# A change to a kernel

A Trainium2 kernel in Tile. Each change is traced through the code before it is run; then its result is given, and at the end why.

## The inputs

From the reference program:

~~~python
kernel_name = 'mk_adaln_d1_jaxref_r4_04c994'
~~~

The reference program's inputs, by name, type and shape:

~~~text
L0_attn_hidden_states: float32 [4, 512, 512]
L0_attn_Wq: float32 [512, 384]
L0_attn_Wk: float32 [512, 384]
L0_attn_Wv: float32 [512, 768]
L0_attn_Wa: float32 [512, 6]
L0_attn_Wb: float32 [512, 6]
L0_attn_Wg: float32 [512, 768]
L0_attn_Wo: float32 [768, 512]
L0_attn_conv_wq: float32 [384, 4]
L0_attn_conv_wk: float32 [384, 4]
L0_attn_conv_wv: float32 [768, 4]
L0_attn_A_log: float32 [6]
L0_attn_dt_bias: float32 [6]
L0_attn_norm_weight: float32 [128]
L0_ffn_w_gate: float32 [2048, 512]
L0_ffn_w_up: float32 [2048, 512]
L0_ffn_w_down: float32 [512, 2048]
L0_c: float32 [4, 512]
L0_wmod: float32 [512, 3072]
~~~

## The kernel

This version passes the check below. Lines that stand in the diff are not repeated here, as marked.

~~~python
from contextlib import ExitStack
import concourse.bass as bass
import concourse.tile as tile
from concourse import mybir
from concourse.masks import make_identity
from concourse._compat import with_exitstack
F32 = mybir.dt.float32
AF = mybir.ActivationFunctionType
ALU = mybir.AluOpType
AX = mybir.AxisListType
PSUM = bass.MemoryType.PSUM
DRAM = bass.MemoryType.DRAM
P = 128
B, T, D = 4, 512, 512
H, DK, DV = 6, 64, 128
FF = 2048
NT = T // P
C = 64
NC = T // C
S = 32
# ... lines 21 to 26 stand in the diff
FAR = -30000.0
NEVER = -3.0e38
@with_exitstack
def adaln_block(
    ctx: ExitStack,
    tc: tile.TileContext,
    x: bass.AP,
    w_q: bass.AP,
    w_k: bass.AP,
    w_v: bass.AP,
    w_ab: bass.AP,
    w_g: bass.AP,
    w_o: bass.AP,
    conv_q: bass.AP,
    conv_k: bass.AP,
    conv_v: bass.AP,
    a_log: bass.AP,
    dt_bias: bass.AP,
    norm_weight: bass.AP,
    w_gate_t: bass.AP,
    w_up_t: bass.AP,
    w_down_t: bass.AP,
    c_t: bass.AP,
    w_mod: bass.AP,
    out: bass.AP,
):
    nc = tc.nc
# ... lines 54 to 60 stand in the diff
    ident = const.tile([P, P], F32, name="ident")
    make_identity(nc, ident)
    eps = const.tile([P, 1], F32, name="eps")
# ... lines 64 to 77 stand in the diff
    pool.memset(blk[C:P, C:P], 1.0)
    upto = wpool.tile([P, P], F32, name="upto")
    pool.affine_select(
        out=upto, in_=blk, pattern=[[1, P]], compare_op=ALU.is_ge, fill=0.0, base=0,
        channel_multiplier=-1,
    )
    start = wpool.tile([P, NC, C + 1], F32, name="start")
    pool.memset(start, NEVER)
    for par in range(2):
        v = start[par * C : (par + 1) * C, par::2, 1:]
        pool.memset(v, 0.0)
        pool.affine_select(
# ... lines 90 to 96 stand in the diff
                t[lo : lo + C, :, 1, :], ident[lo : lo + C, None, lo : lo + C].broadcast_to([C, NT, C])
            )
    kpad = stat.tile([P, 2, NC, C], F32, name="kpad")
    pool.memset(kpad, 0.0)
    qpad = stat.tile([P, 2, NC + 1, C], F32, name="qpad")
    pool.memset(qpad, 0.0)
    for u in range(2):
        us = slice(u * C, (u + 1) * C)
        pool.tensor_copy(qpad[us, u, NC, :], ident[us, us])
    inv_t = [stat.tile([P, NC, 2, C], F32, name=f"inv_t{i}") for i in range(2)]
    for t in inv_t:
        pool.memset(t, 0.0)
    t11 = stat.tile([P, NC, 2, S], F32, name="t11")
    t22 = stat.tile([P, NC, 2, S], F32, name="t22")
    pool.memset(t11, 0.0)
    pool.memset(t22, 0.0)
    xs_ = stat.tile([P, NC, 2, C], F32, name="xs_")
    pool.memset(xs_, 0.0)
    for par in range(2):
        r0 = par * C + S
        pool.tensor_copy(
            xs_[r0 : r0 + S, :, par, S:], ident[r0 : r0 + S, None, r0 : r0 + S].broadcast_to([S, NC, S])
        )
    sc8 = [stat.tile([P, H, NC], F32, name=f"sc8_{i}") for i in range(2)]
    y8 = [stat.tile([P, H, NC], F32, name=f"y8_{i}") for i in range(2)]
    for i in range(2):
        pool.memset(sc8[i], 1.0)
        pool.memset(y8[i], 0.0)
    gd = [dr.tile([H, NC, C + 1], F32, name=f"gd{i}", bufs=1) for i in range(2)]
    yd = [dr.tile([H, NC, C], F32, name=f"yd{i}", bufs=1) for i in range(2)]
    far = stat.tile([H, NC, 1], F32, name="far")
    pool.memset(far, FAR)
    for t in gd:
# ... lines 130 to 136 stand in the diff
            pt = pm[:, : KD * B].rearrange("p (t b) -> p t b", b=B)
            for t in range(KD):
                for k in range(KD):
                    pe.matmul(
                        pt[:, t, :], wm[:, k, t * P : (t + 1) * P], sc_t[:, k, :],
                        start=(k == 0), stop=(k == KD - 1),
                    )
            vec.tensor_scalar_add(mod_t[:, MOD[j]], pt, 1.0 if j in (1, 4) else 0.0)
            return
        for k in range(KD):
            pe.matmul(pm[:B, :], sc_t[:, k, :], wm[:, k, :], start=(k == 0), stop=(k == KD - 1))
        val = w2.tile([P, D], F32, tag="acc", bufs=3, name=f"val{j}")[:B]
        vec.tensor_copy(val, pm[:B, :])
        mag = w2.tile([P, D], F32, tag="tmp", bufs=2, name=f"mag{j}")[:B]
        vec.scalar_tensor_tensor(mag, val, -1.0, val, ALU.mult, ALU.max)
        vec.tensor_scalar(val, val, 0.0, 2.0, ALU.is_ge, ALU.mult)
        vec.tensor_scalar_add(val, val, -1.0)
        vec.scalar_tensor_tensor(mag, mag, 0.25, val, ALU.max, ALU.mult)
        sp.dma_start(gate_d[j // 3], mag)
    modulation(1)
    modulation(0)
    def load(pool_, src, n, name, **kw):
        t = pool_.tile([P, KD, n], F32, name=name, **kw)
        sp.dma_start(t, src.rearrange("(k p) f -> p k f", p=P))
        return t
# ... lines 162 to 174 stand in the diff
        sp.dma_start(cw[nm], src.rearrange("(n p) i -> p n i", p=P))
    neg_a = wpool.tile([P, H], F32, name="neg_a")
    sp.dma_start(neg_a, a_log.partition_broadcast(P))
    act.activation(neg_a, neg_a, AF.Exp)
    pool.tensor_scalar(neg_a, neg_a, -1.0, None, ALU.mult)
    dtb = wpool.tile([P, H], F32, name="dtb")
# ... lines 181 to 219 stand in the diff
                pe.matmul(
                    pv[:, c, :], ht[:, k, c * P : (c + 1) * P], wab[:, k, :],
                    start=(k == 0), stop=(k == KD - 1),
                )
        def small(nm):
            return w2.tile([P, H, NT], F32, tag=nm, bufs=1, name=f"{nm}{b}")
        z, e, t, t2, s, beta = (small(n) for n in ("z", "e", "t", "t2", "s", "beta"))
        gy = w2.tile([P, 2, H, NT], F32, tag="gy", bufs=1, name=f"gy{b}")
        g, y = gy[:, 0], gy[:, 1]
        vec.tensor_tensor(
            z, pv[:, :, 0:H].rearrange("p c h -> p h c"),
            dtb[:, :, None].broadcast_to([P, H, NT]), ALU.add,
        )
        act.activation(beta, pv[:, :, H : 2 * H].rearrange("p c h -> p h c"), AF.Exp, scale=-1.0)
        vec.tensor_scalar_add(beta, beta, 1.0)
        vec.reciprocal(beta, beta)
        vec.scalar_tensor_tensor(e, z, -1.0, z, ALU.mult, ALU.max)
        act.activation(e, e, AF.Exp, scale=-1.0)
        vec.tensor_scalar_add(t, e, 2.0)
        vec.reciprocal(t, t)
        vec.tensor_mul(t, t, e)
        vec.tensor_mul(t2, t, t)
        vec.tensor_scalar_mul(s, t2, 1.0 / 17.0)
        for n in (15.0, 13.0, 11.0, 9.0, 7.0, 5.0, 3.0):
            vec.scalar_tensor_tensor(s, s, 1.0 / n, t2, ALU.add, ALU.mult)
        vec.scalar_tensor_tensor(s, s, 1.0, t, ALU.add, ALU.mult)
        vec.tensor_scalar_max(z, z, 0.0)
        vec.scalar_tensor_tensor(s, s, 2.0, z, ALU.mult, ALU.add)
        vec.tensor_tensor(g, s, neg_a[:, :, None].broadcast_to([P, H, NT]), ALU.mult)
# ... lines 249 to 255 stand in the diff
            for par in range(2):
                r = slice(par * C, (par + 1) * C)
                pool.tensor_scalar(dst[r, :, par::2], src[r], f, None, ALU.mult)
        pgt = ps.tile([P, 512], F32, tag="tr", bufs=1, name=f"pgt{b}")
        pe.transpose(pgt[: 2 * n, :P], gyf, ident)
        gyt = w2.tile([2 * n, P], F32, tag="gyt", bufs=1, name=f"gyt{b}")
        act.copy(gyt, pgt[: 2 * n, :P])
        sp.dma_start(
            gd[b % 2].rearrange("h (c a) i -> (h c) a i", a=2)[:, :, 1:],
            gyt[:n].rearrange("p (a i) -> p a i", a=2),
        )
        sp.dma_start(yd[b % 2].rearrange("h (c a) i -> (h c) (a i)", a=2), gyt[n:])
    def conv_silu(w, col, taps, tcol, ht, nm):
        pp = ps.tile([P, T], F32, tag="mm", name=f"pp_{nm}")
        for k in range(KD):
            pe.matmul(
                pp, w[:, k, col * P : (col + 1) * P], ht[:, k, :], start=(k == 0), stop=(k == KD - 1)
            )
        acc = w2.tile([P, T], F32, tag="acc", bufs=3, name=f"acc_{nm}")
        act.activation(acc, pp, AF.Copy, scale=taps[:, tcol, TAPS - 1 : TAPS])
        for i in range(1, TAPS):
            vec.scalar_tensor_tensor(
                acc[:, i:], pp[:, : T - i], taps[:, tcol, TAPS - 1 - i : TAPS - i], acc[:, i:],
                ALU.mult, ALU.add,
            )
        act.activation(acc, acc, AF.Silu)
        return acc
# ... lines 283 to 289 stand in the diff
        return sq
    ex, at = {}, {}
# ... lines 292 to 302 stand in the diff
                ef, ef, start.rearrange("p c i -> p (c i)"), FAR, ALU.add, ALU.max
            )
            act.activation(ef, ef, AF.Exp)
            pool.tensor_tensor(
                e[:, :, 1:], e[:, :, 1:], sc8[b % 2][:, h, :, None].broadcast_to([P, NC, C]), ALU.mult
            )
            ex[b, h] = e
        yield
        r = unit_norm(kt, 1.0, f"k{n}")
        kf = k_[:, :, 0::2, :]
        vec.tensor_mul(
            kf, kt.rearrange("p (c a i) -> p c a i", a=2, i=C), r.rearrange("p (c a i) -> p c a i", a=2, i=C)
        )
        for u in range(2):
# ... lines 317 to 328 stand in the diff
                    start=True, stop=True,
                )
            vec.tensor_tensor(
                a[:, u * NT : (u + 1) * NT].rearrange("p g a i -> p (g a) i"),
                pa.rearrange("p c (a i) -> p (c a) i", a=2), ex[b, 2 * p + u][:, :, 1:], ALU.mult,
            )
        half = H * NT * 4 // NP
        for r in range(4):
            rows = slice(r * S, (r + 1) * S)
            sp.dma_start(
                ad[b][p * half : (p + 1) * half].rearrange("(g r) j i -> r j g i", r=4)[r],
                a[rows, :, r // 2, (r % 2) * S : (r % 2 + 1) * S],
            )
# ... lines 342 to 350 stand in the diff
        yield
        for j in range(1, S - 1):
            m = S - 1 - j
            v = tmp[:, : m * j].rearrange("p (i c) -> p i c", c=j)
            vec.tensor_tensor(
                v, pm[:, j, j + 1 :, None].broadcast_to([n, m, j]),
                t[:, j : j + 1, :j].broadcast_to([n, m, j]), ALU.mult,
            )
            vec.tensor_add(t[:, j + 1 :, :j], t[:, j + 1 :, :j], v)
            if j % 5 == 0:
                yield
        vec.tensor_copy(pm, t.rearrange("p i c -> p c i"))
        td[b] = dr.tile([n, S, S], F32, tag="td", name=f"td{b}")
        ttd[b] = dr.tile([n, S, S], F32, tag="ttd", name=f"ttd{b}")
        sp.dma_start(td[b], t)
# ... lines 366 to 390 stand in the diff
            h = 2 * p + u
            for par in range(2):
                sp.dma_start(
# ... lines 394 to 400 stand in the diff
            us = slice(u * C, (u + 1) * C)
            eng = vec if u == 0 else pool
            eng.tensor_mul(
                qpad[us, u, :NC, :], qt[us].rearrange("p (c i) -> p c i", i=C),
                r[us].rearrange("p (c i) -> p c i", i=C),
            )
        yield
        vts = []
        for u in range(2):
            vts.append(conv_silu(wv, u, cw["v"], 2 * p + u, ht, f"v{n}_{u}"))
            yield
        rs = []
        for half in range(2):
            rt = w2.tile([P, 2, 2, 2, DV], F32, tag="r", bufs=3, name=f"r{n}_{half}")
            pvt = ps.tile([P, 2, 2, P], F32, tag="tr", bufs=1, name=f"pvt{n}_{half}")
            for u in range(2):
                for c in range(2):
                    cs = slice((2 * half + c) * P, (2 * half + c + 1) * P)
                    pe.transpose(pvt[:, u, c, :], vts[u][:, cs], ident)
            for par in range(2):
                rows = slice(par * C, (par + 1) * C)
                act.activation(
                    rt[rows, :, par].rearrange("p c u v -> p u c v"), pvt[rows], AF.Copy, scale=-1.0
                )
            if half == 0:
                pool.memset(rt[C:P, 0, 0], 0.0)
            rs.append(rt)
        yield
        ls, yk = {}, {}
        for u in range(2):
# ... lines 431 to 442 stand in the diff
                    l[:, :, 1:3, :], pcr[:, :, :, 0, :],
                    e[:, cs, 1:].rearrange("p (c a) i -> p c a i", a=2), ALU.mult,
                )
                vec.tensor_tensor(
                    l[:, :, 0:4:3, :], pcr[:, :, :, 1, :],
                    e[:, cs, C : C + 1].rearrange("p (c a) i -> p c a i", a=2).broadcast_to([P, 2, 2, C]),
                    ALU.mult,
                )
                y = w2.tile([P, 4, C], F32, tag="yk", bufs=4, name=f"yk{n}_{u}_{half}")
                vec.tensor_tensor(
                    y, pc[:, :, 1, :], y8[b % 2][:, h, cs, None].broadcast_to([P, 4, C]), ALU.mult
                )
                ls[u, half], yk[u, half] = l, y
            yield
        sg = w2.tile([P, 2, T], F32, tag="sg", bufs=1, name=f"sg{n}")
        for u in range(2):
            pg = ps.tile([P, T], F32, tag="mm", name=f"pg{n}_{u}")
            for k in range(KD):
                pe.matmul(
                    pg, wg[:, k, u * DV : (u + 1) * DV], ht[:, k, :], start=(k == 0), stop=(k == KD - 1)
                )
            act.activation(sg[:, u, :], pg, AF.Silu)
            yield
        it = inv_t[(NP * b + p) % 2]
        third = H * NT * 4 // NP
        tb, ttb = (
            t[b][p * third : (p + 1) * third].rearrange("(g r) i c -> r i g c", r=4) for t in (td, ttd)
        )
        for par in range(2):
            r0 = par * C
# ... lines 473 to 490 stand in the diff
                    pw[:, c], yk[u, half][:, 2 * i : 2 * i + 2, :], it[:, u * NT + c],
                    start=True, stop=True,
                )
            gs = slice(u * NT, (u + 1) * NT)
            vec.tensor_copy(it[C:P, gs, 0, :], pw[0:C, :, 0, :])
            act.copy(it[0:C, gs, 1, :], pw[C:P, :, 1, :])
        yield
        return dict(b=b, p=p, r=rs, l=ls, it=it, sg=sg)
    def scan(st, ot):
        b, p = st["b"], st["p"]
        n = f"{b}_{p}"
        rs, it = st["r"], st["it"]
        for half in range(2):
            o = w2.tile([P, 2, 2, DV], F32, tag="o", bufs=2, name=f"o{n}_{half}")
            for i in range(4):
                c = 4 * half + i
                t, par = divmod(i, 2)
# ... lines 508 to 518 stand in the diff
                        start=True, stop=True,
                    )
                if c < NC - 1:
                    nh, ni = divmod(c + 1, 4)
# ... lines 523 to 529 stand in the diff
            vec.tensor_reduce(ms, osq, AX.X, ALU.add)
            act.activation(ms, ms, AF.Sqrt, scale=1.0 / DV, bias=eps)
            vec.reciprocal(ms, ms)
            pool.tensor_tensor(of, of, ms[:, :, None].broadcast_to([P, 4, DV]), ALU.mult)
            pot = ps.tile([P, 2, 2, P], F32, tag="tr", bufs=1, name=f"pot{n}_{half}")
            for u in range(2):
                for t in range(2):
                    pe.transpose(pot[:, u, t, :], o[:, t, u, :], ident)
            hs = slice(half * 2 * P, (half + 1) * 2 * P)
            vec.scalar_tensor_tensor(
                ot[:, 2 * p : 2 * p + 2, hs], pot.rearrange("p u t v -> p u (t v)"), nw,
                st["sg"][:, :, hs], ALU.mult, ALU.mult,
# ... lines 542 to 662 stand in the diff
    import concourse.bacc as bacc
    from concourse.bass_utils import run_bass_kernel_spmd
    a = {k: np.asarray(v) for k, v in inputs.items()}
    laid_out = [
        ("x", a[_PRE + "hidden_states"]),
        ("w_q", a[_PRE + "Wq"]),
        ("w_k", a[_PRE + "Wk"]),
        ("w_v", a[_PRE + "Wv"]),
        ("w_ab", np.concatenate([a[_PRE + "Wa"], a[_PRE + "Wb"]], axis=1)),
        ("w_g", a[_PRE + "Wg"]),
        ("w_o", a[_PRE + "Wo"]),
        ("conv_q", a[_PRE + "conv_wq"]),
        ("conv_k", a[_PRE + "conv_wk"]),
        ("conv_v", a[_PRE + "conv_wv"]),
        ("a_log", a[_PRE + "A_log"]),
        ("dt_bias", a[_PRE + "dt_bias"]),
        ("norm_weight", a[_PRE + "norm_weight"]),
        ("w_gate_t", a["L0_ffn_w_gate"].T),
        ("w_up_t", a["L0_ffn_w_up"].T),
        ("w_down_t", a["L0_ffn_w_down"].T),
        ("c_t", a["L0_c"].T),
        ("w_mod", a["L0_wmod"]),
    ]
    nc = bacc.Bacc("TRN2", target_bir_lowering=False, num_devices=1)
    arrays, args = {}, []
    for name, v in laid_out:
        v = np.ascontiguousarray(v)
        arrays[f"in_{name}_dram"] = v
        args.append(
            nc.dram_tensor(f"in_{name}_dram", v.shape, mybir.dt.from_np(v.dtype), kind="ExternalInput").ap()
        )
    out = nc.dram_tensor("out_dram", (B, T, D), F32, kind="ExternalOutput").ap()
    with tile.TileContext(nc) as tc:
        adaln_block(tc, *args, out)
    r = run_bass_kernel_spmd(nc, [arrays], core_ids=[0])
    return r.results[0]["out_dram"]
~~~

## The check

Each version is built for the chip and then run in the instruction-level simulator with its race detector on. The run must end, and the outputs must be finite and agree with the reference within bounds. A version can fail by a data race, a semaphore race, a deadlock, NaN or inf, wrong values, a read of memory that it has not written, or a refusal by the build. The simulator fills memory that was never written with NaN and refuses most reads of bytes that still belong to an earlier tile. Tile gives a tile its slot at its first write; tiles of one tag take their slots in the order in which the code first writes them, while other ready work may be reordered; a deadlock over slots is found when the kernel is built.

## Change 1, to the kernel above

~~~diff
--- before.py
+++ after.py
@@ -21,6 +21,7 @@
 KD = D // P
 NP = H // 2
 NF = FF // P
+NQ = 4
 TAPS = 4
 EPS = 1e-5
 G_FLOOR = -1000.0
@@ -54,7 +55,6 @@
     vec, act, pool, pe, sp = nc.vector, nc.scalar, nc.gpsimd, nc.tensor, nc.sync
     const = ctx.enter_context(tc.tile_pool(name="const", bufs=1))
     dram = ctx.enter_context(tc.tile_pool(name="dram", bufs=1, space=DRAM))
-    xmid = [dram.tile([T, D], F32, name=f"xmid{b}") for b in range(B)]
     gate_d = dram.tile([2, B, D], F32, name="gate_d")
     sc_t = const.tile([P, KD, B], F32, name="sc_t")
     sp.dma_start(sc_t, c_t.rearrange("(k p) b -> p k b", p=P))
@@ -64,14 +64,13 @@
     pool.memset(eps, EPS)
     mod_t = const.tile([P, 4, KD, B], F32, name="mod_t")
     MOD = {0: 0, 1: 1, 3: 2, 4: 3}
-    attn = ExitStack()
-    wpool = attn.enter_context(tc.tile_pool(name="wpool", bufs=1))
-    stat = attn.enter_context(tc.tile_pool(name="stat", bufs=1))
-    big = attn.enter_context(tc.tile_pool(name="big", bufs=2))
-    w1 = attn.enter_context(tc.tile_pool(name="w1", bufs=1))
-    w2 = attn.enter_context(tc.tile_pool(name="w2", bufs=2))
-    dr = attn.enter_context(tc.tile_pool(name="dr", bufs=2, space=DRAM))
-    ps = attn.enter_context(tc.tile_pool(name="ps", bufs=2, space=PSUM))
+    wpool = ctx.enter_context(tc.tile_pool(name="wpool", bufs=1))
+    stat = ctx.enter_context(tc.tile_pool(name="stat", bufs=1))
+    w1 = ctx.enter_context(tc.tile_pool(name="w1", bufs=1))
+    w2 = ctx.enter_context(tc.tile_pool(name="w2", bufs=2))
+    fp = ctx.enter_context(tc.tile_pool(name="fp", bufs=2))
+    dr = ctx.enter_context(tc.tile_pool(name="dr", bufs=2, space=DRAM))
+    ps = ctx.enter_context(tc.tile_pool(name="ps", bufs=2, space=PSUM))
     blk = wpool.tile([P, P], F32, name="blk")
     pool.memset(blk, 0.0)
     pool.memset(blk[0:C, 0:C], 1.0)
@@ -90,7 +89,7 @@
             out=v, in_=v, pattern=[[0, NC // 2], [1, C]], compare_op=ALU.is_equal, fill=NEVER,
             base=0, channel_multiplier=-1,
         )
-    ki = [stat.tile([P, NT, 3, C], F32, name=f"ki{i}") for i in range(4)]
+    ki = [stat.tile([P, NT, 3, C], F32, name=f"ki{i}") for i in range(NP)]
     for t in ki:
         for lo in (0, C):
             pool.tensor_copy(
@@ -130,7 +129,7 @@
         sp.dma_start(t[:, :, 0:1], far)
     act.activation(sc_t, sc_t, AF.Silu)
     def modulation(j):
-        wm = big.tile([P, KD, D], F32, tag="big", name=f"wm{j}")
+        wm = w1.tile([P, KD, D], F32, tag=f"ht{j % 2}", name=f"wm{j}")
         sp.dma_start(wm, w_mod[:, j * D : (j + 1) * D].rearrange("(k p) f -> p k f", p=P))
         pm = ps.tile([P, 512], F32, tag="mm", name=f"pm{j}")
         if j in MOD:
@@ -162,13 +161,12 @@
     def load_x(b):
         ts = []
         for c in range(NT):
-            t = w2.tile([P, D], F32, tag="xt", bufs=4, name=f"xt{b}_{c}")
+            t = w2.tile([P, D], F32, tag="xn", bufs=4, name=f"xt{b}_{c}")
             sp.dma_start(t, x[b, c * P : (c + 1) * P, :])
             ts.append(t)
         return ts
     x0 = load_x(0)
     wab = load(wpool, w_ab, 2 * H, "wab")
-    wk = load(wpool, w_k, H * DK, "wk")
     cw = {}
     for nm, src, n in (("q", conv_q, NP), ("k", conv_k, NP), ("v", conv_v, H)):
         cw[nm] = wpool.tile([P, n, TAPS], F32, name=f"conv_{nm}")
@@ -181,39 +179,40 @@
     sp.dma_start(dtb, dt_bias.partition_broadcast(P))
     nw = wpool.tile([P, 1], F32, name="nw")
     sp.dma_start(nw, norm_weight.rearrange("(p o) -> p o", o=1))
-    wq = load(wpool, w_q, H * DK, "wq")
-    wo = wpool.tile([P, H, D], F32, name="wo")
-    sp.dma_start(wo, w_o.rearrange("(h p) f -> p h f", p=P))
-    def gate_rows(wp, which, b):
-        g = wp.tile([P, D], F32, tag="gate", bufs=1, name=f"gate{which}_{b}")
+    def gate_rows(which, b):
+        g = w1.tile([P, D], F32, tag=f"gate{which}", name=f"gate{which}_{b}")
         sp.dma_start(g, gate_d[which, b].partition_broadcast(P))
         return g
-    def normed_t(pp, wp, hp, b, which, xts, inplace):
-        ht = hp.tile([P, KD, T], F32, tag="big", name=f"ht{which}_{b}")
+    def normed_t(b, which, xts):
+        ht = w1.tile([P, KD, T], F32, tag=f"ht{which}", name=f"ht{which}_{b}")
+        xns = []
         for c in range(NT):
             xt = xts[c]
-            st = wp.tile([P, vec.BN_STATS_DIM], F32, tag="st", name=f"st{which}_{b}_{c}")
+            st = w2.tile([P, vec.BN_STATS_DIM], F32, tag="st", name=f"st{which}_{b}_{c}")
             vec.bn_stats(st, xt)
-            mv = wp.tile([P, vec.BN_AGGR_DIM], F32, tag="mv", name=f"mv{which}_{b}_{c}")
+            mv = w2.tile([P, vec.BN_AGGR_DIM], F32, tag="mv", name=f"mv{which}_{b}_{c}")
             vec.bn_aggr(mv, st)
-            rstd = wp.tile([P, 1], F32, tag="rstd", name=f"rstd{which}_{b}_{c}")
+            rstd = w2.tile([P, 1], F32, tag="rstd", name=f"rstd{which}_{b}_{c}")
             act.activation(rstd, mv[:, 1:2], AF.Sqrt, bias=eps)
             vec.reciprocal(rstd, rstd)
-            xn = xt if inplace else wp.tile([P, D], F32, tag="xn", name=f"xn{which}_{b}_{c}")
+            xn = xt
+            if which == 1:
+                xn = w2.tile([P, D], F32, tag="xn", bufs=4, name=f"xn{b}_{c}")
             vec.tensor_scalar(xn, xt, mv[:, 0:1], rstd, ALU.subtract, ALU.mult)
-            pt = pp.tile([P, KD, P], F32, tag="tr", bufs=1, name=f"pxt{which}_{b}_{c}")
-            for k in range(KD):
-                pe.transpose(pt[:, k, :], xn[:, k * P : (k + 1) * P], ident)
-            for k in range(KD):
-                act.activation(
-                    ht[:, k, c * P : (c + 1) * P], pt[:, k, :], AF.Identity,
-                    bias=mod_t[:, 2 * which, k, b : b + 1],
-                    scale=mod_t[:, 2 * which + 1, k, b : b + 1],
-                )
+            xns.append(xn)
+            yield
+        for k in range(KD):
+            pt = ps.tile([P, NT, P], F32, tag="tr", bufs=1, name=f"pxt{which}_{b}_{k}")
+            for c in range(NT):
+                pe.transpose(pt[:, c, :], xns[c][:, k * P : (k + 1) * P], ident)
+            act.activation(
+                ht[:, k, :], pt.rearrange("p c i -> p (c i)"), AF.Identity,
+                bias=mod_t[:, 2 * which, k, b : b + 1], scale=mod_t[:, 2 * which + 1, k, b : b + 1],
+            )
             yield
         return ht
     def head_scalars(b, ht):
-        pab = ps.tile([P, 512], F32, tag="prep", name=f"pab{b}")
+        pab = ps.tile([P, 512], F32, tag="mm", name=f"pab{b}")
         pv = pab[:, : NT * 2 * H].rearrange("p (c h) -> p c h", h=2 * H)
         for c in range(NT):
             for k in range(KD):
@@ -249,7 +248,7 @@
         vec.tensor_scalar_max(g, g, G_FLOOR)
         n = H * NT
         gyf = gy.rearrange("p a h c -> p (a h c)")
-        pd = ps.tile([P, 512], F32, tag="prep", name=f"pd{b}")
+        pd = ps.tile([P, 512], F32, tag="mm", name=f"pd{b}")
         pe.matmul(pd[:, :n], upto, gyf[:, :n], start=True, stop=True)
         act.activation(gyf[:, n:], pd[:, :n], AF.Exp)
         for dst, src, f in ((sc8[b % 2], beta, -1.0), (y8[b % 2], y, 1.0)):
@@ -283,7 +282,7 @@
     def unit_norm(t, scale, nm):
         sq = w2.tile([P, T], F32, tag="sq", bufs=1, name=f"sq_{nm}")
         pool.tensor_mul(sq, t, t)
-        pn = ps.tile([P, T], F32, tag="prep", name=f"pn_{nm}")
+        pn = ps.tile([P, T], F32, tag="mm", name=f"pn_{nm}")
         pe.matmul(pn, blk, sq, start=True, stop=True)
         act.activation(sq, pn, AF.Sqrt, scale=scale)
         vec.reciprocal(sq, sq)
@@ -292,11 +291,12 @@
     ad, td, ttd = {}, {}, {}
     def keys(b, p, ht):
         n = f"{b}_{p}"
-        k_ = ki[(NP * b + p) % 4]
-        kt = conv_silu(wk, p, cw["k"], p, ht, f"k{n}")
+        k_ = ki[p]
+        wk = load(w2, w_k[:, p * P : (p + 1) * P], P, f"wk{n}", tag="wkq")
+        kt = conv_silu(wk, 0, cw["k"], p, ht, f"k{n}")
         for u in range(2):
             h = 2 * p + u
-            e = w2.tile([P, NC, C + 1], F32, tag="ex", bufs=7, name=f"ex{b}_{h}")
+            e = w2.tile([P, NC, C + 1], F32, tag="ex", bufs=H, name=f"ex{b}_{h}")
             ef = e.rearrange("p c i -> p (c i)")
             sp.dma_start(ef, gd[b % 2][h].rearrange("c i -> (c i)").partition_broadcast(P))
             vec.tensor_tensor_scan(
@@ -317,12 +317,12 @@
             us = slice(u * C, (u + 1) * C)
             pool.tensor_copy(kpad[us, u].rearrange("p (c a) i -> p c a i", a=2), kf[us])
         yield
-        a = w2.tile([P, NC, 2, C], F32, tag="at", bufs=4, name=f"at{n}")
+        a = w2.tile([P, NC, 2, C], F32, tag="at", bufs=NP, name=f"at{n}")
         at[b, p] = a
         if p == 0:
             ad[b] = dr.tile([H * NT * 4, S, S], F32, tag="ad", name=f"ad{b}")
         for u in range(2):
-            pa = ps.tile([P, NT, P], F32, tag="prep", name=f"pa{n}_{u}")
+            pa = ps.tile([P, NT, P], F32, tag="mm", name=f"pa{n}_{u}")
             for c in range(NT):
                 pe.matmul(
                     pa[:, c, :], kpad[:, u, 2 * c : 2 * c + 2, :], k_[:, c, 0::2, :],
@@ -342,9 +342,9 @@
         yield
     def inverses(b):
         n = H * NT * 4
-        pm = w1.tile([n, S, S], F32, tag="pm", name=f"pm_{b}")
+        pm = w2.tile([P, S, S], F32, tag="r", bufs=3, name=f"pm_{b}")[:n]
         sp.dma_start(pm, ad[b])
-        t = w1.tile([n, S, S], F32, tag="ti", name=f"ti_{b}")
+        t = w2.tile([P, S, S], F32, tag="r", bufs=3, name=f"ti_{b}")[:n]
         tmp = w1.tile([n, S * S // 4], F32, tag="tip", name=f"tip_{b}")
         vec.tensor_copy(t, pm.rearrange("p j i -> p i j"))
         vec.memset(t.rearrange("p i j -> p (i j)")[:, :: S + 1], 1.0)
@@ -366,25 +366,20 @@
         sp.dma_start(ttd[b], pm)
         yield
     hts = {}
-    def ahead(b, part):
-        if part == 0:
-            xts = x0 if b == 0 else load_x(b)
-            hts[b] = yield from normed_t(ps, w2, big, b, 0, xts, True)
-            head_scalars(b, hts[b])
-            if b == 0:
-                for j in (2, 3, 4, 5):
-                    modulation(j)
-            yield
-            yield from keys(b, 0, hts[b])
-        elif part == 1:
-            yield from keys(b, 1, hts[b])
-            yield from keys(b, 2, hts[b])
-        else:
-            yield from inverses(b)
+    def first_part(b):
+        hts[b] = yield from normed_t(b, 0, x0 if b == 0 else load_x(b))
+        head_scalars(b, hts[b])
+        if b == 0:
+            for j in (2, 3, 4, 5):
+                modulation(j)
+        yield
+        for p in range(NP):
+            yield from keys(b, p, hts[b])
     def prepare(b, p):
         n = f"{b}_{p}"
         ht = hts[b]
-        k_ = ki[(NP * b + p) % 4]
+        k_ = ki[p]
+        wq = load(w2, w_q[:, p * P : (p + 1) * P], P, f"wq{n}", tag="wkq")
         wv = load(w2, w_v[:, p * 2 * DV : (p + 1) * 2 * DV], 2 * DV, f"wv{n}", tag="wvg", bufs=3)
         wg = load(w2, w_g[:, p * 2 * DV : (p + 1) * 2 * DV], 2 * DV, f"wg{n}", tag="wvg", bufs=3)
         for u in range(2):
@@ -394,7 +389,7 @@
                     ex[b, h][(1 - par) * C : (2 - par) * C, par::2, 1:],
                     yd[b % 2][h, par::2, :].partition_broadcast(C),
                 )
-        qt = conv_silu(wq, p, cw["q"], p, ht, f"q{n}")
+        qt = conv_silu(wq, 0, cw["q"], p, ht, f"q{n}")
         yield
         r = unit_norm(qt, float(DK), f"q{n}")
         for u in range(2):
@@ -431,12 +426,12 @@
             h = 2 * p + u
             e = ex[b, h]
             for half in range(2):
-                pc = ps.tile([P, 4, 2, C], F32, tag="prep", name=f"pc{n}_{u}_{half}")
+                pc = ps.tile([P, 4, 2, C], F32, tag="mm", name=f"pc{n}_{u}_{half}")
                 for i in range(4):
                     c = 4 * half + i
                     lhs = k_[:, c // 2, c % 2 : c % 2 + 2, :]
                     pe.matmul(pc[:, i], lhs, qpad[:, u, c : NC + 1 : NC - c, :], start=True, stop=True)
-                l = w2.tile([P, 2, 4, C], F32, tag="l", bufs=6, name=f"l{n}_{u}_{half}")
+                l = w2.tile([P, 2, 4, C], F32, tag="l", bufs=5, name=f"l{n}_{u}_{half}")
                 cs = slice(4 * half, 4 * half + 4)
                 pcr = pc.rearrange("p (c a) s i -> p c a s i", a=2)
                 vec.tensor_tensor(
@@ -473,18 +468,18 @@
             sp.dma_start(t11[r0 : r0 + S, :, par, :], tb[2 * par])
             sp.dma_start(t22[r0 + S : r0 + C, :, par, :], ttb[2 * par + 1])
             sp.dma_start(it[r0 : r0 + S, :, par, :S], ttb[2 * par])
-        px = ps.tile([P, NC, 2, S], F32, tag="prep", name=f"px{n}")
+        px = ps.tile([P, NC, 2, S], F32, tag="mm", name=f"px{n}")
         for g in range(NC):
             pe.matmul(px[:, g], at[b, p][:, g], t11[:, g], start=True, stop=True)
         act.copy(xs_[:, :, :, :S], px)
         yield
-        pxt = ps.tile([P, NC, 2, S], F32, tag="prep", name=f"pxt{n}")
+        pxt = ps.tile([P, NC, 2, S], F32, tag="mm", name=f"pxt{n}")
         for g in range(NC):
             pe.matmul(pxt[:, g], xs_[:, g], t22[:, g], start=True, stop=True)
         act.copy(it[:, :, :, S:], pxt)
         yield
         for u in range(2):
-            pw = ps.tile([P, NT, 2, C], F32, tag="prep", name=f"pw{n}_{u}")
+            pw = ps.tile([P, NT, 2, C], F32, tag="mm", name=f"pw{n}_{u}")
             for c in range(NT):
                 half, i = divmod(c, 2)
                 pe.matmul(
@@ -508,11 +503,11 @@
                 tok = slice(par * C, (par + 1) * C)
                 cha = slice((1 - par) * C, (2 - par) * C)
                 r = rs[half][:, t, par]
-                pf = ps.tile([P, 2, DV], F32, tag="seq", bufs=3, name=f"pf{n}_{c}")
+                pf = ps.tile([P, 2, DV], F32, tag="seq", bufs=2, name=f"pf{n}_{c}")
                 for u in range(2):
                     pe.matmul(pf[:, u], it[:, u * NT + c // 2], r[:, u], start=True, stop=True)
                 act.copy(r[tok], pf[tok])
-                pm = ps.tile([P, 2, DV], F32, tag="seq", bufs=3, name=f"pm{n}_{c}")
+                pm = ps.tile([P, 2, DV], F32, tag="seq", bufs=2, name=f"pm{n}_{c}")
                 for u in range(2):
                     pe.matmul(
                         pm[:, u], st["l"][u, half][:, t, 2 * par : 2 * par + 2, :], r[:, u],
@@ -523,7 +518,7 @@
                     vec.tensor_copy(rs[nh][tok, ni // 2, ni % 2], pm[tok])
                 act.copy(o[tok, t], pm[cha])
                 yield
-            osq = w2.tile([P, 4, DV], F32, tag="osq", bufs=1, name=f"osq{n}_{half}")
+            osq = w2.tile([P, 4, DV], F32, tag="sq", bufs=1, name=f"osq{n}_{half}")
             of = o.rearrange("p t u v -> p (t u) v")
             pool.tensor_mul(osq, of, of)
             ms = w2.tile([P, 4], F32, tag="ms", name=f"ms{n}_{half}")
@@ -542,121 +537,120 @@
             )
             yield
     def project(b, ot):
-        ga = gate_rows(w2, 0, b)
+        ga = gate_rows(0, b)
+        wos = []
+        for p in range(NP):
+            t = w2.tile([P, 2, D], F32, tag="wvg", bufs=3, name=f"wo{b}_{p}")
+            sp.dma_start(t, w_o[p * 2 * DV : (p + 1) * 2 * DV, :].rearrange("(h p) f -> p h f", p=P))
+            wos.append(t)
+        mids[b] = []
         for c in range(NT):
-            xr = w2.tile([P, D], F32, tag="xt", bufs=4, name=f"xr{b}_{c}")
-            sp.dma_start(xr, x[b, c * P : (c + 1) * P, :])
+            xm = fp.tile([P, D], F32, tag="xm", bufs=4, name=f"xm{b}_{c}")
+            sp.dma_start(xm, x[b, c * P : (c + 1) * P, :])
             pw = ps.tile([P, D], F32, tag="mm", name=f"pwo{b}_{c}")
             for h in range(H):
                 pe.matmul(
-                    pw, ot[:, h, c * P : (c + 1) * P], wo[:, h, :], start=(h == 0), stop=(h == H - 1)
+                    pw, ot[:, h, c * P : (c + 1) * P], wos[h // 2][:, h % 2, :],
+                    start=(h == 0), stop=(h == H - 1),
                 )
             tmp = w2.tile([P, D], F32, tag="tmp", bufs=2, name=f"tmpa{b}_{c}")
             vec.tensor_mul(tmp, pw, ga)
-            pool.tensor_add(tmp, tmp, xr)
-            sp.dma_start(xmid[b][c * P : (c + 1) * P, :], tmp)
-            yield
+            pool.tensor_add(xm, xm, tmp)
+            mids[b].append(xm)
+            yield
+    def feed_forward(b):
+        xm = mids[b]
+        ht = yield from normed_t(b, 1, xm)
+        gb = gate_rows(1, b)
+        hids, wdn = {}, {}
+        def down(q):
+            for c in range(NT):
+                pd = ps.tile([P, D], F32, tag="ffn", bufs=3, name=f"pd{b}_{q}_{c}")
+                for i in range(NQ):
+                    pe.matmul(
+                        pd, hids[q, i][:, c * P : (c + 1) * P], wdn[q, i // 2][:, i % 2, :],
+                        start=(i == 0), stop=(i == NQ - 1),
+                    )
+                tmp = w2.tile([P, D], F32, tag="tmp", bufs=2, name=f"tmpf{b}_{q}_{c}")
+                vec.tensor_mul(tmp, pd, gb)
+                pool.tensor_add(xm[c], xm[c], tmp)
+                if q == NF // NQ - 1:
+                    sp.dma_start(out[b, c * P : (c + 1) * P, :], xm[c])
+                yield
+        for i in range(NF):
+            q, j = divmod(i, NQ)
+            cs = slice(i * P, (i + 1) * P)
+            w = fp.tile([P, 2, KD, P], F32, tag="fw", bufs=3, name=f"wgu{b}_{i}")
+            for a, src in enumerate((w_gate_t, w_up_t)):
+                sp.dma_start(w[:, a], src[:, cs].rearrange("(k p) f -> p k f", p=P))
+            if j % 2 == 1:
+                wd = fp.tile([P, 2, D], F32, tag="fwd", bufs=2, name=f"wdn{b}_{i}")
+                sp.dma_start(
+                    wd, w_down_t[(i - 1) * P : (i + 1) * P, :].rearrange("(j p) d -> p j d", p=P)
+                )
+                wdn[q, j // 2] = wd
+            pgu = []
+            for a in range(2):
+                pj = ps.tile([P, T], F32, tag="ffn", bufs=3, name=f"pgu{b}_{i}_{a}")
+                for k in range(KD):
+                    pe.matmul(pj, w[:, a, k, :], ht[:, k, :], start=(k == 0), stop=(k == KD - 1))
+                pgu.append(pj)
+            hid = fp.tile([P, T], F32, tag="hid", bufs=6, name=f"hid{b}_{i}")
+            act.activation(hid, pgu[0], AF.Silu)
+            vec.tensor_mul(hid, hid, pgu[1])
+            hids[q, j] = hid
+            yield
+            if j == 0 and q > 0:
+                yield from down(q - 1)
+        yield from down(NF // NQ - 1)
+    mids = {}
+    def stepped(gens):
+        got = [None] * len(gens)
+        left = dict(enumerate(gens))
+        while left:
+            for i, gen in list(left.items()):
+                try:
+                    next(gen)
+                except StopIteration as e:
+                    got[i] = e.value
+                    del left[i]
+                    continue
+                yield
+        return got
     def together(gens, steps):
-        got = [None] * len(gens)
         left = dict(enumerate(gens))
         while left:
             for i, gen in list(left.items()):
                 try:
                     for _ in range(steps[i]):
                         next(gen)
-                except StopIteration as e:
-                    got[i] = e.value
+                except StopIteration:
                     del left[i]
-        return got
     outs = {}
     def second_half(st):
         b, p = st["b"], st["p"]
         if p == 0:
             outs[b] = w1.tile([P, H, T], F32, tag="ot", name=f"ot{b}")
         yield from scan(st, outs[b])
-        if p == NP - 1:
-            yield from project(b, outs[b])
-    def chain(*gens):
-        for g in gens:
-            yield from g
-    together([chain(*(ahead(0, i) for i in range(3)))], (1,))
-    ready = together([prepare(0, 0)], (1,))[0]
-    for i in range(B * NP):
-        b, p = divmod(i, NP)
-        gens, steps = [second_half(ready)], [1]
-        if i + 1 < B * NP:
-            gens.append(prepare(*divmod(i + 1, NP)))
-            steps.append(1)
-        if b + 1 < B:
-            gens.append(ahead(b + 1, p))
-            steps.append(1)
-        if p == NP - 1:
-            together(gens[2:], (1,))
-            gens, steps = gens[:2], steps[:2]
-        got = together(gens, steps)
-        ready = got[1] if len(got) > 1 else None
-    attn.close()
-    def load_ffn(pool_, i):
-        cs = slice(i * P, (i + 1) * P)
-        tiles = []
-        for nm, src in (("wgt", w_gate_t), ("wup", w_up_t)):
-            t = pool_.tile([P, KD, P], F32, name=f"{nm}{i}")
-            sp.dma_start(t, src[:, cs].rearrange("(k p) f -> p k f", p=P))
-            tiles.append(t)
-        t = pool_.tile([P, D], F32, name=f"wdn{i}")
-        sp.dma_start(t, w_down_t[cs, :])
-        return [*tiles, t]
-    with ExitStack() as ffn:
-        fw = ffn.enter_context(tc.tile_pool(name="fw", bufs=1))
-        fh = ffn.enter_context(tc.tile_pool(name="fh", bufs=2))
-        f2 = ffn.enter_context(tc.tile_pool(name="f2", bufs=2))
-        pf_ = ffn.enter_context(tc.tile_pool(name="pf", bufs=3, space=PSUM))
-        def load_mid(b):
-            ts = []
-            for c in range(NT):
-                t = f2.tile([P, D], F32, tag="xt", bufs=8, name=f"xm{b}_{c}")
-                sp.dma_start(t, xmid[b][c * P : (c + 1) * P, :])
-                ts.append(t)
-            return ts
-        xm = load_mid(0)
-        weights = [load_ffn(fw, i) for i in range(NF)]
-        for b in range(B):
-            if b > 0:
-                xm = load_mid(b)
-            ht = together([normed_t(pf_, f2, fh, b, 1, xm, False)], (1,))[0]
-            gb = gate_rows(f2, 1, b)
-            acc = [
-                pf_.tile([P, D], F32, tag=f"acc{c}", bufs=1, name=f"pacc{b}_{c}") for c in range(NT)
-            ]
-            def down(i, hid):
-                for c in range(NT):
-                    pe.matmul(
-                        acc[c], hid[:, c * P : (c + 1) * P], weights[i][2],
-                        start=(i == 0), stop=(i == NF - 1),
-                    )
-            last = None
-            for i in range(NF):
-                pgu = []
-                for j in range(2):
-                    pj = pf_.tile([P, T], F32, tag="mm", name=f"pgu{b}_{i}_{j}")
-                    for k in range(KD):
-                        pe.matmul(
-                            pj, weights[i][j][:, k, :], ht[:, k, :],
-                            start=(k == 0), stop=(k == KD - 1),
-                        )
-                    pgu.append(pj)
-                if last is not None:
-                    down(i - 1, last)
-                hid = f2.tile([P, T], F32, tag="hid", bufs=3, name=f"hid{b}_{i}")
-                act.activation(hid, pgu[0], AF.Silu)
-                vec.tensor_mul(hid, hid, pgu[1])
-                last = hid
-            down(NF - 1, last)
-            for c in range(NT):
-                y = f2.tile([P, D], F32, tag="y", bufs=3, name=f"y{b}_{c}")
-                vec.tensor_mul(y, acc[c], gb)
-                pool.tensor_add(y, y, xm[c])
-                sp.dma_start(out[b, c * P : (c + 1) * P, :], y)
+    def attention(b):
+        yield from first_part(b)
+        ready = yield from stepped([inverses(b), prepare(b, 0)])
+        for p in range(NP):
+            gens = [second_half(ready[-1])]
+            if p + 1 < NP:
+                gens.append(prepare(b, p + 1))
+            ready = yield from stepped(gens)
+    for b in range(B + 1):
+        gens, steps = [], []
+        if b < B:
+            gens.append(attention(b))
+            steps.append(5)
+        if b > 0:
+            gens.append(feed_forward(b - 1))
+            steps.append(2)
+        together(gens, steps)
+        if b < B:
+            together([project(b, outs[b])], (1,))
 _PRE = "L0_attn_"
 def kernel(**inputs):
     import numpy as np
~~~

### Trace

1. The hunks in order.
 - Constants: NQ = 4 is added.
 - Pools: `xmid` goes. `attn` and `big` go. `wpool`, `stat`, `w1`, `w2`, `dr`, `ps` now live to the end, and `fp` is new.
 - `ki` falls from 4 tiles to 3.
 - `modulation`: `wm` moves from `big` (bufs=2) to `w1`, tag `f"ht{j % 2}"` (bufs=1).
 - `load_x` uses tag `xn`. `wk`, `wq`, `wo` are no longer resident.
 - `normed_t`: `ht` moves to `w1`, tag `f"ht{which}"`. Transposes are grouped per k.
 - PSUM tag `prep` becomes `mm`. `seq` goes from 3 bufs to 2.
 - `keys`: weights in tag `wkq`, `ex` bufs=6, `at` bufs=3.
 - `inverses`: `pm` and `t` move into tag `r`.
 - `ahead` becomes `first_part`. `l` gets 5 bufs. `osq` moves to tag `sq`.
 - `project` keeps `xm` in SBUF and loads `wo` through `wvg`. The FFN becomes a generator with tags `fw`, `fwd`, `hid`, `ffn`.
 - The driver runs attention(b) beside feed_forward(b-1).

2. PSUM banks. All of these tiles are 2 KiB or less, one bank each. `mm` takes 2, `tr` 1, `seq` 2, `ffn` 3, giving 8 banks. The Trainium skill's PSUM page gives 8 banks per partition, so this fits exactly.

3. SBUF space is tight, so bytes per partition are added.
 - const: ident 512, sc_t 64, mod_t 256 and eps 4, about 840.
 - wpool: blk 512, upto 512, start 2080, wab 192 and small ones, about 3540.
 - stat: ki 9216, kpad 4096, qpad 4608, inv_t 8192, t11 and t22 4096, xs_ 4096, sc8 and y8 768, far 32, giving 35104.
 - w1: ht0 and ht1 16384, gates 4096, ot 12288, tip 1024, giving 33792.
 - w2: xn 8192, acc 6144, tmp 4096, statistics 72, small 576, gy and gyt 704, sq 2048, wkq 4096, ex 12480, at 12288, r 12288, wvg 12288, l 10240, yk 4096, sg 4096, o 4096, ms 32, giving 97832.
 - fp: xm 8192, fw 12288, fwd 8192, hid 12288, giving 40960.
 The total is about 212068 against about 212,800 (about 208 KiB usable, by the Trainium skill's SBUF page). It fits by about 700 bytes before padding of the smallest tiles, and the residue stays uncertain.

4. `ki` with three tiles: keys(b, p) writes `ki[p]`, and prepare(b, p) reads it. attention(b+1) starts only after attention(b) has been traced in full, so Tile orders the rewrite behind the old readers. The identity column is set once for each of the three. No stale read.

5. Tag `r`, 3 slots, 4 KiB each. Does `r{n}_1` of prepare(b, 0) wait on something that waits for it? `pm_` and `ti_` hold two slots, `r_0` the third, and `r_1` waits until `inverses` releases one. What remains of `inverses` is vector work on `t`, `pm`, `tmp` and the DMAs to `td` and `ttd`. None of it needs `r` or `tr`, so it can be scheduled ahead. This wait ends.

6. Tag `sq`: `unit_norm` results are consumed before the next yield, and `osq` by the following reduce. The holders do not need another `sq`. Tag `hid`: at `down(q-1)` four old tiles and one new one are live, against 6 slots. `fwd`: the two tiles of group q-1 are read in `down(q-1)`, traced at j=0, before j=1 of group q claims a slot. These close.

7. Tag `xn`, 4 slots: for b>0 `load_x(b)` takes all four, and the FFN's four come after five attention steps. The attention's remaining transposes precede the FFN's `pxt` tiles in code order, so they free the slots. It closes.

8. `modulation` and the `ht` tags. First trips: `modulation(1)` writes `wm1` in `ht1` and `modulation(0)` writes `wm0` in `ht0`. Each is read by its matmuls and is then free. `normed_t(0, 0, ...)` then writes `ht0_0`, tag `ht0`, into the single slot that `wm0` leaves. So far this runs.

9. Next, `first_part(0)` executes
 `hts[b] = yield from normed_t(...)`, `head_scalars(b, hts[b])`, then `for j in (2, 3, 4, 5): modulation(j)`.
 For j=2 the tag is `ht{2 % 2}` = `ht0`, pool `w1`, `bufs=1`: the slot that `ht0_0` occupies. The first write of `wm2` is `sp.dma_start(wm, w_mod[...])`, and it must wait for the release of `ht0_0`.

10. When is `ht0_0` released? A release depends on all accessors. They are head_scalars (done), then `conv_silu(wk, 0, ..., ht, ...)` in keys(0, 0..2), the q and v convolutions in prepare(0, 0..2), and `pg` in the same. All stand after `modulation(2)` in the code.

11. Could those accessors run first, letting `wm2` wait late? The matmuls of `modulation(2)` first write `pm2`, tag `mm`: `pe.matmul(pm[:B, :], sc_t[:, k, :], wm[:, k, :], ...)`. They need `wm2` loaded. The next `mm` tile in code order after the modulations is `pp_k0_0` of keys(0, 0). Tiles of one tag are first written in code order, so `pp_k0_0` cannot take an `mm` slot before `pm2` is written, even though two slots exist. The same holds for `acc`: `val2` precedes `acc_k0_0`.

12. The chain closes: `wm2` waits for `ht0_0` to be released; that release waits for the matmul into `pp_k0_0`; `pp_k0_0` waits its turn behind `pm2`; `pm2` waits for `wm2`. Before the change, `big` had two slots, so `ht0_0` kept one while `wm2` through `wm5` passed through the other. Here j=3 and j=5 (tag `ht1`) would be free to run, but j=2 and j=4 share the slot with the live activations.

13. Later places: `project` reads `wos` from three `wvg` slots, after prepare's weights are finished. `mids[b]` is set in `project`, traced before feed_forward(b). `out` is written only on the last q. These raise nothing further.

14. Weighing. The cycle of step 12 does not depend on a schedule: the single `ht0` slot and the code order of the `mm` first writes force it in the first batch, while slots are being assigned. The space margin of step 3 is narrow but positive by this count, so a space refusal is only a lesser possibility. The forecast is that the build finds a deadlock over slots at `wm2`.

Verdict before the run: it deadlocks (chance of passing: 5 in 100).

### Result

The version deadlocked.

~~~text
DeadlockException: Deadlock detected!
Tile wm2_332 (needed by I-333, InstDMACopy from kernel.py::133) is waiting for a slot of tag 'ht0' of pool 'w1' (bufs=1); all of that tag's slots are held by ht0_0_215.
Tile wm5_387 (needed by I-388, InstDMACopy from kernel.py::133) is waiting for a slot of tag 'ht1' of pool 'w1' (bufs=1); all of that tag's slots are held by wm3_347.
Tile wk0_2_501 (needed by I-502, InstDMACopy from kernel.py::159) is waiting for a slot of tag 'wkq' of pool 'w2' (bufs=2); all of that tag's slots are held by wk0_0_402, wk0_1_452.
Tile wg0_1_797 (needed by I-798, InstDMACopy from kernel.py::159) is waiting for a slot of tag 'wvg' of pool 'w2' (bufs=3); all of that tag's slots are held by wg0_0_560, wv0_0_558, wv0_1_795.
Tile wgu0_3_1988 (needed by I-1989, InstDMACopy from kernel.py::585) is waiting for a slot of tag 'fw' of pool 'fp' (bufs=3); all of that tag's slots are held by wgu0_0_1870, wgu0_1_1886, wgu0_2_1972.
Tile wdn0_5_2223 (needed by I-2224, InstDMACopy from kernel.py::588) is waiting for a slot of tag 'fwd' of pool 'fp' (bufs=2); all of that tag's slots are held by wdn0_1_1889, wdn0_3_1991.
Tile xm1_0_3058 (needed by I-3059, InstDMACopy from kernel.py::549) is waiting for a slot of tag 'xm' of pool 'fp' (bufs=4); all of that tag's slots are held by xm0_0_1410, xm0_1_1422, xm0_2_1434, xm0_3_1446.
If the tiles on a line above must be live at the same time, raise bufs= for their tag or give some of them another tag.
  line 689, in kernel: with tile.TileContext(nc) as tc:
~~~

## Trying a fix

Steps 9 to 12 already found this fault. `wm2_332` needs tag `ht0`, pool `w1`, bufs=1, and `ht0_0_215` holds it. The odd matrices collide with no activations: `wm5_387` merely follows `wm3_347` through `ht1`. Matrices 2 and 4 therefore have to pass through `ht1`, free until `ht1_0`.

~~~diff
--- before.py
+++ after.py
@@ -130,5 +130,5 @@
     act.activation(sc_t, sc_t, AF.Silu)
     def modulation(j):
-        wm = w1.tile([P, KD, D], F32, tag=f"ht{j % 2}", name=f"wm{j}")
+        wm = w1.tile([P, KD, D], F32, tag=f"ht{min(j, 1)}", name=f"wm{j}")
         sp.dma_start(wm, w_mod[:, j * D : (j + 1) * D].rearrange("(k p) f -> p k f", p=P))
         pm = ps.tile([P, 512], F32, tag="mm", name=f"pm{j}")
~~~

Only `wm0` now uses `ht0`, before `ht0_0`; matrices 1 to 5 follow one another through `ht1`, each freed by its own matmuls, and `ht1_0` comes after `wm5`. No bytes or PSUM banks are added. The remaining risks are a hidden wait, such as five `l` slots or the shared `r` slots, and the narrow SBUF margin. By the code order the second half of each scan frees the last `l` slot, so a pass is likely. Chance of passing: 83 in 100.

The patched version passed the check.

The run confirms that the build finds slots for all tiles and that the values agree; the patched version was not run on a chip. The patch cures the fault, and the shared-slot plan stays. Each load of `wm3` to `wm5` waits for the preceding matrix's matmuls, as it did before the change in the one slot of `big` that `ht0_0` left. "Therefore have to pass through `ht1`" is too strong: by the code, tag `ot`, 12288 bytes and unwritten until the first scan, could serve too.

## Why change 1 failed

The deciding rule is the one given with the check: tiles of one tag are first written in code order. It turns the shared slot into a circle, since the activations' later readers write `mm` tiles behind the staged matrix's own product. Before the change, `big` had `bufs=2`, so one slot stayed free beside the activations. Moving the loop to a later place inside `attention` does not suffice while a later `prepare` still reads `ht0_0`.

On a chip. The build stops while the instructions are being ordered, so no program exists and nothing reaches a chip.

The trace in hindsight. Steps 9 to 11 and the circle of step 12 decided it. Step 12 is false in one place: "j=3 and j=5 (tag `ht1`) would be free to run". `pm3` may not be first written before `pm2`, so `wm3` gets its slot and its load but not the matmuls that release it, and `wm5` waits behind it.

The SBUF sum of step 3 recounts to about 212068 bytes and the banks of step 2 to 8. The doubt about space, left open for the padding of small tiles, and the `r`, `sq`, `xn` and `hid` waits of steps 5 to 7 are settled by the patched version, which keeps those pools and tags and passes.

To carry over. When a staging tile is moved into a single-slot tag of a long-lived tile, list that tile's later readers and check whether any of them must wait for the staging tile's own consumer, because it needs that consumer's result or because a first write of another tag stands behind it; moving the call later helps only if no such reader remains after it.
